# A change to a kernel

A Trainium2 kernel in raw Bass. Each change is traced through the code before it is run; then its result is given, and at the end why.

## The inputs

From the reference program:

~~~python
kernel_name = 'mk_seq_postln_d1_jaxref_r8_8d3795'
~~~

The reference program's inputs, by name, type and shape:

~~~text
L0_attn_x: float32 [8, 512, 128]
L0_attn_Wq_down: float32 [128, 1024]
L0_attn_Wk_down: float32 [128, 1024]
L0_attn_Wv_down: float32 [128, 1024]
L0_attn_Wq_up_c: float32 [64, 4]
L0_attn_Wq_up_e: float32 [64, 4]
L0_attn_Wk_up_c: float32 [64, 4]
L0_attn_Wk_up_e: float32 [64, 4]
L0_attn_Wv_up: float32 [64, 8]
L0_attn_Wc: float32 [128, 128]
L0_ffn_weight: float32 [128, 128]
L0_ffn_bias: float32 [128]
~~~

## The kernel

This version passes the check below. Parts that the changes do not touch are left out, as marked.

~~~python
from contextlib import ExitStack
import concourse.bass as bass
from concourse import mybir
F32 = mybir.dt.float32
BF16 = mybir.dt.bfloat16
I32 = mybir.dt.int32
ACT = mybir.ActivationFunctionType
ALU = mybir.AluOpType
AX = mybir.AxisListType
P = 128
NB, T, C = 8, 512, 128
H, L = 16, 64
DH = C // H
DE = DH // 2
TB = T // P
HG = 4
GROUPS = H // HG
# ... lines 18 to 24 stand in the diff
EPS_LN = 1e-5
FP6_MAX = 7.5
EPS_MX = 1e-30
MAGIC = 1.5 * 2 ** 20
NEG_BIG = -3.0e38
# ... lines 30 to 37 stand in the diff
    return not isinstance(b, int) or 0 <= b < NB
def is_group(n):
# ... lines 40 to 46 stand in the diff
    if what == "mT":
# ... lines 48 to 54 stand in the diff
        i -= 1
        if i < 0:
            i, b = len(uses) - 1, b - 1
            if isinstance(b, int) and b < -2:
                return None
        g, _, what = uses[i]
        if use_happens(what, b, g):
            return what, use_count(what, b, g)
def reached(eng, sem, count):
    if not isinstance(count, int) or count > 0:
        eng.wait_ge(sem, count)
def settle(eng, sem):
    eng.sem_inc(sem, 1)
def all_steps(eng, step):
    for b in range(-2, 2):
        step(b, b % 2)
    with eng.Fori(1, 3) as it:
        step(it * 2, 0)
# ... lines 73 to 80 stand in the diff
        def ps(name, shape, dt=F32):
            return ctx.enter_context(nc.psum_tensor(name, shape, dt))
        def sem(name):
# ... lines 84 to 97 stand in the diff
        neg_max = [sb(f"neg_max{i}", [P, HG, TB]) for i in range(2)]
        max_rest = sb("max_rest", [P, HG * TB])
# ... lines 100 to 104 left out
        yT = sb("yT", [P, T])
# ... lines 106 to 115 left out
        amax = sb("amax", [P, TB * NQ])
        mx_scale = sb("mx_scale", [P, TB * NQ])
        mx_inv = sb("mx_inv", [P, TB * NQ])
        t_q = sb("t_q", [P, T])
        pow2 = sb("pow2", [P, T])
        c_even = sb("c_even", [P, T])
        c_odd = sb("c_odd", [P, T])
        r_even = sb("r_even", [P, T])
        r_odd = sb("r_odd", [P, T])
        xq = sb("xq", [P, T])
        xqT = sb("xqT", [P, T])
        ident = sb("ident", [P, P])
# ... lines 128 to 176 stand in the diff
        e_mid_ready = sem("e_mid_ready")
# ... lines 178 to 180 left out
        sq_ready = sem("sq_ready")
        sq_taken = sem("sq_taken")
# ... lines 183 to 187 left out
        sk_ready = sem("sk_ready")
        exp_ready = sem("exp_ready")
        diag_cleared = sem("diag_cleared")
# ... lines 191 to 211 left out
        settled = sem("settled")
# ... lines 213 to 228 stand in the diff
                sp.wait_ge(c_parts_ready, b + 1)
# ... lines 230 to 246 left out
            def copy_rows(b, par):
# ... lines 248 to 253 left out
                for j in range(PARTS):
                    for i in range(1, PARTS):
                        sp.dma_start(k_stack[par][j * w + i * DH:j * w + (i + 1) * DH, :, :],
                                     k_stack[par][j * w:j * w + DH, :, :]).then_inc(rows_copied, 16)
            def step(b, par):
# ... lines 259 to 269 stand in the diff
                            sp.dma_start(x_res[:], x[b - 1].rearrange("(a p) c -> p a c", p=P)) \
# ... lines 271 to 294 left out
            all_steps(sp, step)
# ... lines 296 to 344 stand in the diff
                elif what == "mT":
                    pe.wait_ge(max_parts_ready, n + 2)
                    settle(pe, settled)
                    mm = pe.transpose(mT_ps, max_parts[(g + 1) % 2][:, :], ident_bf[:])
# ... lines 349 to 353 left out
                elif what == "yT":
                    pe.wait_ge(bank_taken["oT"], GROUPS * b)
                    for t in range(TB):
                        mm = pe.transpose(misc[:, t * P:(t + 1) * P],
# ... lines 358 to 364 stand in the diff
                elif what == "xqT":
                    pe.wait_ge(xq_ready, b)
                    for t in range(TB):
                        mm = pe.transpose(misc[:, t * P:(t + 1) * P], xq[:, t * C:(t + 1) * C], ident[:])
# ... lines 369 to 373 left out
                mm.then_inc(bank_ready[what], 1)
            def query_scores(m, g, s, b, par):
                h0 = HG * ((g + 2) % GROUPS)
# ... lines 377 to 384 stand in the diff
                    qb, heads = 1, [h0 + 2 * (s - 8), h0 + 2 * (s - 8) + 1]
                else:
# ... lines 387 to 478 stand in the diff
                                act.wait_ge(consts_set, 1)
# ... lines 480 to 488 left out
                        if (g, s) == (1, 5) and is_batch(b - 1):
                            act.wait_ge(bank_ready["yT"], b)
                            reached(act, bank_ready["attn"], b - 1)
                            nc.scalar.activation(yT[:], misc[:], ACT.Copy).then_inc(bank_taken["yT"], 1)
                        if (g, s) == (3, 6) and is_batch(b - 1):
# ... lines 494 to 500 stand in the diff
            all_steps(act, step)
        @block.vector
        def _(dve):
            links = [0]
            def link(ins):
                links[0] += 1
                ins.then_inc(w_step, 1)
                dve.wait_ge(w_step, links[0])
# ... lines 509 to 517 left out
            def normalise(i, dst, src, b, done):
                dve.wait_ge(ln_rstd[i], b + 1)
                for t in range(TB):
                    ins = nc.vector.tensor_scalar(dst[:, t, :], src[:, t, :], mean_var[i][:, t, 0:1],
                                                  rstd[i][:, t:t + 1], ALU.subtract, ALU.mult)
                ins.then_inc(done, 1)
# ... lines 524 to 587 stand in the diff
                o = misc[:].rearrange("p (t j v) -> p t j v", t=TB, j=HG)
                reached(dve, bank_taken["oT"], n)
                nc.vector.reciprocal(inv_sum[:, :, :], o[:, :, :, DH]).then_inc(inv_sum_ready, 1)
# ... lines 591 to 593 left out
                nc.vector.tensor_tensor(y[:, :, HG * g:HG * (g + 1), :], o[:, :, :, 0:DH],
                                        inv_sum[:, :, :].unsqueeze(3).to_broadcast([P, TB, HG, DH]),
                                        ALU.mult).then_inc(bank_taken["oT"], 1)
# ... lines 597 to 624 stand in the diff
                            dve.wait_ge(bank_ready["attn"], b)
# ... lines 626 to 669 left out
                        if (g, s) == (3, 10):
                            dve.wait_ge(bank_taken["ffn"], b)
                            ln_statistics(1, r2, b - 1)
# ... lines 673 to 684 stand in the diff
            pool.memset(neg_mask[:], 0.0).then_inc(zeros_set, 1)
            pool.wait_ge(zeros_set, 3)
# ... lines 687 to 691 left out
            for i in range(2):
                pool.memset(v_aug[i][:], 0.0).then_inc(zeros_set, 1)
# ... lines 694 to 700 stand in the diff
                for g in range(GROUPS):
                    n = GROUPS * b + g
                    pr = probs[g % 2]
                    for s in range(SLOTS):
                        if s == 0 and is_group(n + 1):
                            m, i = n + 1, (g + 1) % 2
# ... lines 707 to 713 stand in the diff
                            pool.wait_ge(max_hi_ready, m + 1)
                            nc.gpsimd.tensor_tensor(max_rest[:], nm, mp[:, 0:w], ALU.subtract) \
# ... lines 716 to 718 left out
                            cast(mp[:, w:2 * w], max_rest[:]).then_inc(max_mid_ready, 1)
# ... lines 720 to 734 stand in the diff
                              .then_inc(diag_cleared, 1)
                            pool.wait_ge(exp_ready, KTILES * (n + 1))
# ... lines 737 to 741 left out
                        for i, gs, ok, cnt in ((1, (0, 0), is_batch(b - 2), b - 1), (0, (2, 0), is_batch(b - 1), b)):
                            if (g, s) == gs and ok:
# ... lines 744 to 747 left out
                                pool.wait_ge(ln_var_eps[i], cnt)
                                nc.gpsimd.tensor_tensor(rstd[i][:], var_eps[i][:], neg_half[:], ALU.pow) \
# ... lines 750 to 756 stand in the diff
                                cast(cp[:, 1, :], c_rest[:]).then_inc(c_mid_ready, 1)
                                pool.wait_ge(c_mid_ready, cnt)
# ... lines 759 to 766 stand in the diff
                            if (g, s) == (1, 3):
                                pool.wait_ge(e_rot_ready, cnt)
# ... lines 769 to 779 left out
                            if (g, s) == (1, 8):
                                pool.wait_ge(e_mid_ready, cnt)
                                nc.gpsimd.tensor_tensor(ep[:, 2, :], e_rest[:], ep[:, 1, :], ALU.subtract) \
# ... lines 783 to 788 stand in the diff
                                                        bias_sb[:, :].unsqueeze(1).to_broadcast([P, TB, C]),
                                                        ALU.add).then_inc(x1b_ready, 1)
# ... lines 791 to 803 left out
                            if (g, s) == (3, 4):
                                pool.wait_ge(q_ready, b)
                                reached(pool, bank_ready["xqT"], b - 1)
                                nc.gpsimd.tensor_tensor(
                                    xq[:].rearrange("p (n k) -> p n k", k=QB),
                                    t_q[:].rearrange("p (n k) -> p n k", k=QB),
# ... lines 810 to 837 stand in the diff
    out = nc.dram_tensor("out_0_dram", (NB, T, C), _mybir.dt.float32, kind="ExternalOutput").ap()
    build(nc, *args, out)
    r = _run(nc, [arrays], core_ids=[0])
    return r.results[0]["out_0_dram"]
~~~

## The check

Each version is built for the chip and then run in the instruction-level simulator with its race detector on. The run must end, and the outputs must be finite and agree with the reference within bounds. A version can fail by a data race, a semaphore race, a deadlock, NaN or inf, wrong values, a read of memory that it has not written, or a refusal by the build. The simulator fills memory that was never written with NaN and refuses most reads of bytes that still belong to an earlier tile.

## Change 1, to the kernel above

~~~diff
--- before.py
+++ after.py
@@ -18,7 +18,8 @@
 PARTS = 3
 STACK = PARTS * PARTS * DH
 SLOTS = 11
-KTILES = 5
+QTILES = 6
+KTILES = 10
 VW = 32
 QB = 32
 NQ = C // QB
@@ -30,8 +31,8 @@
 TWO_ONES = 1.0 + 0x3F80 / 2 ** 23
 SCALE = float(DH) ** -0.5
 def misc_uses():
-    return [(0, 3, "mT"), (0, 5, "xT"), (0, 7, "projC"), (0, 9, "projE"), (0, 10, "oT"),
-            (1, 1, "projR"), (1, 3, "mT"), (1, 4, "v"), (1, 5, "yT"), (1, 7, "attn"), (1, 10, "oT"),
+    return [(0, 3, "mT"), (0, 5, "projC"), (0, 7, "projE"), (0, 9, "projR"), (0, 10, "oT"),
+            (1, 1, "v"), (1, 3, "mT"), (1, 5, "yT"), (1, 7, "attn"), (1, 10, "oT"),
             (2, 3, "mT"), (2, 10, "oT"),
             (3, 3, "mT"), (3, 6, "xqT"), (3, 8, "ffn"), (3, 10, "oT")]
 def is_batch(b):
@@ -40,7 +41,7 @@
     return not isinstance(n, int) or 0 <= n < NB * GROUPS
 def use_count(what, b, g):
     n = GROUPS * b + g
-    return {"xT": b + 3, "projC": b + 3, "projE": b + 3, "projR": b + 3, "v": b + 2,
+    return {"projC": b + 3, "projE": b + 3, "projR": b + 3, "v": b + 2,
             "yT": b, "attn": b, "xqT": b, "ffn": b, "mT": n + 2, "oT": n}[what]
 def use_happens(what, b, g):
     n = GROUPS * b + g
@@ -48,7 +49,7 @@
         return is_group(n + 1)
     if what == "oT":
         return is_group(n - 1)
-    return is_batch(b + {"xT": 2, "projC": 2, "projE": 2, "projR": 2, "v": 1}.get(what, -1))
+    return is_batch(b + {"projC": 2, "projE": 2, "projR": 2, "v": 1}.get(what, -1))
 def use_before(b, i):
     uses = misc_uses()
     while True:
@@ -73,8 +74,7 @@
         step(it * 2 + 1, 1)
     for b in range(6, NB + 2):
         step(b, b % 2)
-def build(nc, x, wq_down, wk_down, wv_down, wq_up_c, wq_up_e, wk_up_c, wk_up_e, wv_up, wc, ffn_w, ffn_b,
-          cos_tab, sin_tab, out):
+def build(nc, x, xT_dram, downT, up, wc, ffn_w, ffn_b, rotary, out):
     with ExitStack() as ctx:
         def sb(name, shape, dt=F32):
             return ctx.enter_context(nc.sbuf_tensor(name, shape, dt))
@@ -84,14 +84,14 @@
             return ctx.enter_context(nc.semaphore(name))
         q_stack = [sb(f"q_stack{i}", [P, H, T], BF16) for i in range(2)]
         k_stack = [sb(f"k_stack{i}", [P, H, T], BF16) for i in range(2)]
-        probs = [sb(f"probs{i}", [P, KTILES, 1024]) for i in range(2)]
+        probs = [sb(f"probs{i}", [P, HG + 1, 1024]) for i in range(2)]
         v_aug = [sb(f"v_aug{i}", [P, TB, H, VW]) for i in range(2)]
-        x_in = [sb(f"x_in{i}", [P, TB, C]) for i in range(2)]
         xT = [sb(f"xT_{i}", [P, T]) for i in range(2)]
         c_parts = [sb(f"c_parts{i}", [P, PARTS, T], BF16) for i in range(2)]
         e_parts = [sb(f"e_parts{i}", [P, PARTS, T], BF16) for i in range(2)]
         c_rest = sb("c_rest", [P, T])
         e_cos = sb("e_cos", [P, T])
+        r_sb = sb("r_sb", [P, T])
         e_sin = sb("e_sin", [P, T])
         e_rot = sb("e_rot", [P, T])
         e_rest = sb("e_rest", [P, T])
@@ -128,49 +128,43 @@
         ident_bf = sb("ident_bf", [P, P], BF16)
         neg_mask = sb("neg_mask", [P, HG, P], BF16)
         neg_half = sb("neg_half", [P, TB])
-        cos_sb = sb("cos_sb", [P, T])
-        sin_sb = sb("sin_sb", [P, T])
-        up_sb = sb("up_sb", [P, 4 * DE + DH])
-        up_q = sb("up_q", [P, 3, DE, 2])
-        up_k = sb("up_k", [P, 3, DE, 2])
-        up_v = sb("up_v", [P, 2, DH])
+        rotary_sb = sb("rotary_sb", [P, 2, T])
+        cos_sb, sin_sb = rotary_sb[:, 0, :], rotary_sb[:, 1, :]
+        up_sb = sb("up_sb", [P, 2 * 3 * DE * 2 + 2 * DH])
         w_cer = sb("w_cer", [P, 3, C])
         w_v = sb("w_v", [P, C])
         wc_sb = sb("wc_sb", [P, C])
         ffn_in = sb("ffn_in", [P, C])
         ffn_wT = sb("ffn_wT", [P, C])
         bias_sb = sb("bias_sb", [P, C])
-        w_down = probs[0][:, 0:3, :]
         w_downT = probs[1][:, 0:3, :]
-        sq_ps = [ps(f"sq_ps{i}", [P, T]) for i in range(2)]
-        sk_ps = [ps(f"sk_ps{i}", [P, 1024]) for i in range(2)]
+        sq_ps = [ps(f"sq_ps{i}", [P, 2, T]) for i in range(2)]
+        sk_ps = [ps(f"sk_ps{i}", [P, T]) for i in range(2)]
         o_ps = ps("o_ps", [P, T])
         misc = ps("misc", [P, T])
         mT_ps = misc[0:PARTS * HG * TB, 0:P // 2].bitcast(BF16)
-        uses = ["xT", "projC", "projE", "projR", "v", "yT", "attn", "xqT", "ffn", "mT", "oT"]
+        uses = ["projC", "projE", "projR", "v", "yT", "attn", "xqT", "ffn", "mT", "oT"]
         bank_ready = {u: sem(f"{u}_ready") for u in uses}
         bank_taken = {u: sem(f"{u}_taken") for u in uses}
-        w_loaded = {k: sem(f"w_loaded_{k}") for k in ("down", "up", "late")}
+        w_loaded = {k: sem(f"w_loaded_{k}") for k in ("qk", "v", "up", "rotary", "late")}
         ffn_loaded = sem("ffn_loaded")
         ones_set = sem("ones_set")
         consts_set = sem("consts_set")
+        idents_zeroed = sem("idents_zeroed")
         zeros_set = sem("zeros_set")
-        up_zeroed = sem("up_zeroed")
-        up_set = sem("up_set")
-        wT_ready = sem("wT_ready")
-        wT_taken = sem("wT_taken")
         w_fused = sem("w_fused")
         w_fused_sb = sem("w_fused_sb")
         ffn_q_ready = sem("ffn_q_ready")
         ffn_wT_ready = sem("ffn_wT_ready")
         ffn_wT_sb = sem("ffn_wT_sb")
         w_step = sem("w_step")
-        x_loaded = sem("x_loaded")
+        xT_loaded = sem("xT_loaded")
         x_res_loaded = sem("x_res_loaded")
         c_hi_ready = sem("c_hi_ready")
         c_rest_ready = sem("c_rest_ready")
         c_mid_ready = sem("c_mid_ready")
         c_parts_ready = sem("c_parts_ready")
+        e_sin_ready = sem("e_sin_ready")
         e_rot_ready = sem("e_rot_ready")
         e_hi_ready = sem("e_hi_ready")
         e_rest_ready = sem("e_rest_ready")
@@ -213,16 +207,15 @@
         block = ctx.enter_context(nc.Block())
         @block.sync
         def _(sp):
-            for i, w in enumerate((wq_down, wk_down, wv_down)):
-                sp.dma_start(w_down[:, i, :], w).then_inc(w_loaded["down"], 16)
-            for half in range(2):
-                rows = slice(half * L, half * L + L)
-                for i, w in enumerate((wq_up_c, wq_up_e, wk_up_c, wk_up_e)):
-                    sp.dma_start(up_sb[rows, i * DE:(i + 1) * DE], w).then_inc(w_loaded["up"], 16)
-                sp.dma_start(up_sb[rows, 4 * DE:], wv_up).then_inc(w_loaded["up"], 16)
+            w_view = downT.rearrange("w (g p) c -> w p g c", p=P)
+            sp.dma_start(up_sb[:], up).then_inc(w_loaded["up"], 16)
+            for i in range(3):
+                sp.dma_start(w_downT[:, i, :].rearrange("p (g c) -> p g c", c=C), w_view[i]) \
+                  .then_inc(w_loaded["qk" if i < 2 else "v"], 16)
+                if i == 1:
+                    sp.dma_start(xT[0][:], xT_dram[0]).then_inc(xT_loaded, 16)
+                    sp.dma_start(rotary_sb[:], rotary).then_inc(w_loaded["rotary"], 16)
             sp.dma_start(ffn_in[:], ffn_w).then_inc(ffn_loaded, 16)
-            sp.dma_start(cos_sb[:], cos_tab).then_inc(w_loaded["late"], 16)
-            sp.dma_start(sin_sb[:], sin_tab).then_inc(w_loaded["late"], 16)
             sp.dma_start(wc_sb[:], wc).then_inc(w_loaded["late"], 16)
             sp.dma_start(bias_sb[:], ffn_b.partition_broadcast(P)).then_inc(w_loaded["late"], 16)
             def place_rows(b, par):
@@ -259,11 +252,10 @@
                 for g in range(GROUPS):
                     n = GROUPS * b + g
                     if g == 0:
-                        if is_batch(b + 2):
-                            reached(sp, bank_ready["xT"], b + 2)
+                        if is_batch(b + 2) and not (isinstance(b, int) and b == -2):
+                            reached(sp, bank_ready["v"], b + 1)
                             settle(sp, settled)
-                            sp.dma_start(x_in[par][:], x[b + 2].rearrange("(a p) c -> p a c", p=P)) \
-                              .then_inc(x_loaded, 16)
+                            sp.dma_start(xT[par][:], xT_dram[b + 2]).then_inc(xT_loaded, 16)
                         if is_batch(b - 1):
                             reached(sp, bank_taken["attn"], b - 1)
                             settle(sp, settled)
@@ -296,49 +288,43 @@
             sp.wait_ge(out_stored, 16 * NB)
         @block.tensor
         def _(pe):
-            banks = [sk_ps[0][:, 0:T], sk_ps[0][:, T:], sk_ps[1][:, 0:T], sk_ps[1][:, T:],
-                     sq_ps[0][:], sq_ps[1][:]]
-            pe.wait_ge(zeros_set, 2)
-            pe.wait_ge(w_loaded["down"], 16 * 3)
-            for k in range(6):
-                for i in range(4):
-                    c0 = (k % 2) * T + i * P
-                    mm = pe.transpose(banks[k][:, i * P:(i + 1) * P], w_down[:, k // 2, c0:c0 + P], ident[:])
-                mm.then_inc(wT_ready, 1)
-            pe.wait_ge(up_set, 1)
-            pe.wait_ge(wT_taken, 6)
+            pe.wait_ge(w_loaded["up"], 16)
+            pe.wait_ge(w_loaded["qk"], 32)
             cer = misc[:, 0:3 * C].rearrange("p (k s d h) -> p k s d h", k=3, s=2, h=H)
-            for i, (up, half) in enumerate(((up_q, 0), (up_k, 1))):
+            w = 3 * DE * 2
+            for i in range(2):
+                up_i = up_sb[:, i * w:(i + 1) * w].rearrange("p (k d h) -> p k d h", k=3, h=2)
                 for pair in range(H // 2):
-                    pe.matmul(cer[:, :, half, :, 2 * pair:2 * pair + 2],
-                              w_downT[:, i, pair * P:(pair + 1) * P], up[:, :, :, :],
-                              start=True, stop=True, skip_group_check=True)
+                    mm = pe.matmul(cer[:, :, i, :, 2 * pair:2 * pair + 2],
+                                   w_downT[:, i, pair * P:(pair + 1) * P], up_i,
+                                   start=True, stop=True, skip_group_check=True)
+            mm.then_inc(w_fused, 1)
+            pe.wait_ge(w_loaded["v"], 16)
             for pair in range(H // 2):
                 mm = pe.matmul(o_ps[:, 2 * DH * pair:2 * DH * (pair + 1)],
-                               w_downT[:, 2, pair * P:(pair + 1) * P],
-                               up_v[:, :, :].rearrange("p a d -> p (a d)"),
+                               w_downT[:, 2, pair * P:(pair + 1) * P], up_sb[:, 2 * w:],
                                start=True, stop=True, skip_group_check=True)
             mm.then_inc(w_fused, 1)
-            pe.wait_ge(ffn_q_ready, 1)
-            pe.transpose(sq_ps[0][:, 0:C], xq[:, 0:C], ident[:]).then_inc(ffn_wT_ready, 1)
-            pe.wait_ge(w_fused_sb, 2)
-            pe.wait_ge(ffn_wT_sb, 1)
+            def linear_weight():
+                pe.wait_ge(zeros_set, 2)
+                pe.wait_ge(ffn_q_ready, 1)
+                pe.transpose(sq_ps[0][:, 0, 0:C], xq[:, 0:C], ident[:]).then_inc(ffn_wT_ready, 1)
+                pe.wait_ge(ffn_wT_sb, 1)
             def use_misc(i, b, par):
                 g, _, what = misc_uses()[i]
                 n = GROUPS * b + g
                 before = use_before(b, i)
                 if before is not None:
                     pe.wait_ge(bank_taken[before[0]], before[1])
-                if what == "xT":
-                    pe.wait_ge(x_loaded, 16 * (b + 3))
-                    for t in range(TB):
-                        mm = pe.transpose(misc[:, t * P:(t + 1) * P], x_in[par][:, t, :], ident[:])
-                elif what in ("projC", "projE", "projR"):
+                if what in ("projC", "projE", "projR"):
                     kind = ("projC", "projE", "projR").index(what)
-                    pe.wait_ge(bank_taken["xT"], b + 3)
+                    pe.wait_ge(xT_loaded, 16 * (b + 3))
+                    if isinstance(b, int) and b == -2:
+                        pe.wait_ge(w_fused_sb, 1)
                     mm = pe.matmul(misc[:], w_cer[:, kind, :], xT[par][:], start=True, stop=True)
                 elif what == "v":
-                    pe.wait_ge(bank_taken["xT"], b + 2)
+                    if isinstance(b, int) and b == -1:
+                        pe.wait_ge(w_fused_sb, 2)
                     for t in range(TB):
                         mm = pe.matmul(misc[:, t * C:(t + 1) * C], xT[1 - par][:, t * P:(t + 1) * P], w_v[:],
                                        start=True, stop=True)
@@ -358,7 +344,7 @@
                                           y[:, t, :, :].rearrange("p h d -> p (h d)"), ident[:])
                 elif what == "attn":
                     pe.wait_ge(bank_taken["yT"], b)
-                    pe.wait_ge(w_loaded["late"], 16 * 4)
+                    pe.wait_ge(w_loaded["late"], 16 * 2)
                     for t in range(TB):
                         mm = pe.matmul(misc[:, t * C:(t + 1) * C], yT[:, t * P:(t + 1) * P], wc_sb[:],
                                        start=True, stop=True)
@@ -377,8 +363,10 @@
                 q, k = q_stack[par], k_stack[par]
                 if s == 0 and g == 2:
                     pe.wait_ge(rows_copied, (PARTS - 1 + PARTS * (PARTS - 1)) * 16 * (b + 1))
-                reached(pe, sq_taken, SLOTS * m + s - 1)
-                ps_t = sq_ps[(g + s) % 2]
+                tile = s // 2
+                if s % 2 == 0:
+                    reached(pe, sq_taken, QTILES * m + tile - 1)
+                bank = sq_ps[tile % 2][:, s % 2, :]
                 if s < 8:
                     qb, heads = 3 - s // 4, [h0 + s % 4]
                 elif s < 10:
@@ -387,92 +375,96 @@
                     qb, heads = 0, list(range(h0, h0 + HG))
                 width = (qb + 1) * P
                 for i, h in enumerate(heads):
-                    pe.matmul(ps_t[:, i * width:(i + 1) * width], q[0:STACK, h, qb * P:(qb + 1) * P],
+                    pe.matmul(bank[:, i * width:(i + 1) * width], q[0:STACK, h, qb * P:(qb + 1) * P],
                               k[0:STACK, h, 0:width], start=(i == 0), stop=False, skip_group_check=True)
                 nh = len(heads)
-                diag = ps_t[:, 0:nh * width].rearrange("p (h k) -> p h k", h=nh)[:, :, qb * P:width]
-                pe.matmul(diag, ident_bf[:], neg_mask[:, 0:nh, :], start=False, stop=True,
-                          skip_group_check=True).then_inc(sq_ready, 1)
+                diag = bank[:, 0:nh * width].rearrange("p (h k) -> p h k", h=nh)[:, :, qb * P:width]
+                mm = pe.matmul(diag, ident_bf[:], neg_mask[:, 0:nh, :], start=False, stop=True,
+                               skip_group_check=True)
+                if s % 2 == 1 or s == 10:
+                    mm.then_inc(sq_ready, 1)
             def key_scores(n, g, u, par):
                 if u == 0:
                     pe.wait_ge(max_rows_placed, 16 * (n + 1))
                 reached(pe, exp_ready, KTILES * n + u - 1)
-                ps_t = sk_ps[(g + u) % 2]
+                ps_t = sk_ps[u % 2]
                 q, k = q_stack[par], k_stack[par]
                 h0 = HG * g
-                if u < 4:
-                    pieces = [(h0 + u, 0, 0), (h0 + u, 1, T), (h0 + u, 3, T + 3 * P)]
+                if u >= 8:
+                    pieces = [(h0 + 2 * (u - 8) + i, 2, 2 * P * i) for i in range(2)]
+                elif u % 2 == 0:
+                    pieces = [(h0 + u // 2, 0, 0)]
                 else:
-                    pieces = [(h0 + i, 2, 2 * P * i) for i in range(HG)]
+                    pieces = [(h0 + u // 2, 1, 0), (h0 + u // 2, 3, 3 * P)]
                 for h, kb, col in pieces:
                     mm = pe.matmul(ps_t[:, col:col + T - kb * P], k[:, h, kb * P:(kb + 1) * P],
                                    q[:, h, kb * P:T], start=True, stop=True, skip_group_check=True)
                 mm.then_inc(sk_ready, 1)
-            def weigh_values(n, g, i, b, par):
-                kb = (0, 1, 3, 2)[i]
-                if i == 0:
+            turns = {1: [(0, 0, 256)], 2: [(0, 256, 512)], 4: [(1, 128, 384)], 5: [(1, 384, 512), (3, 384, 512)],
+                     7: [(2, 256, 512)]}
+            cleared = {1: 2, 2: 2, 4: 2, 5: 3, 7: 4}
+            def weigh_values(n, g, s, b, par):
+                if s == 1:
                     reached(pe, o_taken, n)
                     if g == 0:
                         pe.wait_ge(bank_taken["v"], b + 1)
-                pe.wait_ge(diag_cleared, 4 * n + (2, 2, 3, 4)[i])
+                pe.wait_ge(diag_cleared, 4 * n + cleared[s])
                 pr = probs[g % 2]
-                for j in range(HG):
-                    if kb == 2:
-                        p_t = pr[:, 4, 2 * P * j:2 * P * (j + 1)]
-                    else:
-                        col = (0, T, None, T + 3 * P)[kb]
-                        p_t = pr[:, j, col:col + T - kb * P]
-                    mm = pe.matmul(o_ps[VW * j:VW * (j + 1), kb * P:T], v_aug[par][:, kb, HG * g + j, :], p_t,
-                                   start=(i == 0), stop=(i == 3), skip_group_check=True)
-                if i == 3:
+                for kb, q0, q1 in turns[s]:
+                    for j in range(HG):
+                        if kb == 2:
+                            p_t = pr[:, HG, 2 * P * j:2 * P * (j + 1)]
+                        else:
+                            col = (0, T - P, None, T)[kb]
+                            p_t = pr[:, j, col + q0:col + q1]
+                        mm = pe.matmul(o_ps[VW * j:VW * (j + 1), q0:q1], v_aug[par][:, kb, HG * g + j, :],
+                                       p_t, start=(s == 1), stop=(s == 7), skip_group_check=True)
+                if s == 7:
                     mm.then_inc(o_ready, 1)
             def step(b, par):
                 for g in range(GROUPS):
                     n = GROUPS * b + g
+                    if isinstance(n, int) and n == -2:
+                        linear_weight()
                     for s in range(SLOTS):
                         if is_group(n + 2):
                             query_scores(n + 2, g, s, b + (g >= 2), par if g < 2 else 1 - par)
-                        if is_group(n) and s % 2 == 0 and s < 10:
-                            key_scores(n, g, s // 2, par)
-                        if is_group(n - 1) and s % 2 == 1 and s < 8:
-                            weigh_values(n - 1, (g - 1) % GROUPS, s // 2, b if g else b - 1,
-                                         par if g else 1 - par)
+                        if is_group(n) and s < KTILES:
+                            key_scores(n, g, s, par)
+                        if is_group(n - 1) and s in turns:
+                            weigh_values(n - 1, (g - 1) % GROUPS, s, b if g else b - 1, par if g else 1 - par)
                         for i, (ug, us, what) in enumerate(misc_uses()):
                             if (ug, us) == (g, s) and use_happens(what, b, g):
                                 use_misc(i, b, par)
             all_steps(pe, step)
         @block.scalar
         def _(act):
-            for k in (0, 2, 4):
-                act.wait_ge(wT_ready, k + 1)
-                src = (sk_ps[0][:, 0:T], None, sk_ps[1][:, 0:T], None, sq_ps[0][:])[k]
-                nc.scalar.activation(w_downT[:, k // 2, (k % 2) * T:(k % 2 + 1) * T], src, ACT.Copy) \
-                  .then_inc(wT_taken, 1)
             act.wait_ge(w_fused, 1)
             nc.scalar.activation(w_cer[:, :, :].rearrange("p k c -> p (k c)"), misc[:, 0:3 * C], ACT.Copy) \
               .then_inc(w_fused_sb, 1)
+            act.wait_ge(w_fused, 2)
             nc.scalar.activation(w_v[:], o_ps[:, 0:C], ACT.Copy).then_inc(w_fused_sb, 1)
             def step(b, par):
                 for g in range(GROUPS):
                     n = GROUPS * b + g
                     for s in range(SLOTS):
-                        if is_group(n) and s % 2 == 0 and s < 10:
-                            u = s // 2
-                            act.wait_ge(sk_ready, KTILES * n + u + 1)
-                            if u == 0:
+                        if is_group(n) and s < KTILES:
+                            act.wait_ge(sk_ready, KTILES * n + s + 1)
+                            if s == 0:
                                 reached(act, o_ready, n - 1)
-                            nc.scalar.activation(probs[g % 2][:, u, :], sk_ps[(g + u) % 2][:, :], ACT.Exp,
-                                                 scale=SCALE).then_inc(exp_ready, 1)
+                            half = s % 2 * T
+                            nc.scalar.activation(probs[g % 2][:, s // 2, half:half + T], sk_ps[s % 2][:],
+                                                 ACT.Exp, scale=SCALE).then_inc(exp_ready, 1)
+                        if (g, s) == (0, 9) and is_batch(b + 2):
+                            act.wait_ge(bank_ready["projR"], b + 3)
+                            reached(act, e_sin_ready, b + 2)
+                            nc.scalar.activation(r_sb[:], misc[:], ACT.Copy).then_inc(bank_taken["projR"], 1)
                         if (g, s) == (0, 5) and is_batch(b + 2):
-                            act.wait_ge(bank_ready["xT"], b + 3)
-                            reached(act, bank_ready["v"], b + 1)
-                            nc.scalar.activation(xT[par][:], misc[:], ACT.Copy).then_inc(bank_taken["xT"], 1)
-                        if (g, s) == (0, 7) and is_batch(b + 2):
                             act.wait_ge(bank_ready["projC"], b + 3)
                             reached(act, rows_placed, 4 * PARTS * 16 * (b + 1))
                             nc.scalar.activation(c_parts[par][:, 0, :], misc[:], ACT.Copy) \
                               .then_inc(c_hi_ready, 1)
-                        if (g, s) == (1, 4) and is_batch(b + 1):
+                        if (g, s) == (1, 1) and is_batch(b + 1):
                             act.wait_ge(bank_ready["v"], b + 2)
                             reached(act, o_ready, GROUPS * b)
                             if isinstance(b, int) and b == -1:
@@ -494,7 +486,7 @@
                             act.wait_ge(bank_ready["xqT"], b)
                             reached(act, bank_ready["ffn"], b - 1)
                             nc.scalar.activation(xqT[:], misc[:], ACT.Copy).then_inc(bank_taken["xqT"], 1)
-                        if s == 7 and is_group(n - 1):
+                        if s == 8 and is_group(n - 1):
                             act.wait_ge(o_ready, n)
                             reached(act, bank_ready["oT"], n - 2)
                             nc.scalar.activation(o_sb[(g + 1) % 2][:], o_ps[:], ACT.Copy).then_inc(o_taken, 1)
@@ -524,64 +516,43 @@
             for i in range(2):
                 ins = nc.vector.memset(k_stack[i][64:128, :, :].bitcast(F32), TWO_ONES)
             ins.then_inc(ones_set, 1)
-            dve.wait_ge(up_zeroed, 3)
-            dve.wait_ge(w_loaded["up"], 16 * 10)
-            for hh in range(2):
-                rows = slice(hh * L, hh * L + L)
-                for up, c0 in ((up_q, 0), (up_k, 2 * DE)):
-                    nc.vector.tensor_copy(up[rows, 0, :, hh], up_sb[rows, c0:c0 + DE])
-                    nc.vector.tensor_copy(up[rows, 1, :, hh], up_sb[rows, c0 + DE:c0 + 2 * DE])
-                    e = up_sb[rows, c0 + DE:c0 + 2 * DE].rearrange("p (i two) -> p i two", two=2)
-                    r = up[rows, 2, :, hh].rearrange("p (i two) -> p i two", two=2)
-                    nc.vector.tensor_copy(r[:, :, 0], e[:, :, 1])
-                    nc.vector.tensor_copy(r[:, :, 1], e[:, :, 0])
-                ins = nc.vector.tensor_copy(up_v[rows, hh, :], up_sb[rows, 4 * DE:])
-            ins.then_inc(up_set, 1)
-            for k in (1, 3, 5):
-                dve.wait_ge(wT_ready, k + 1)
-                src = (None, sk_ps[0][:, T:], None, sk_ps[1][:, T:], None, sq_ps[1][:])[k]
-                nc.vector.tensor_copy(w_downT[:, k // 2, (k % 2) * T:(k % 2 + 1) * T], src) \
-                  .then_inc(wT_taken, 1)
-            dve.wait_ge(ffn_loaded, 16)
-            blocks = lambda a: a[:, 0:C].rearrange("p (n k) -> p n k", k=QB)
-            per_block = lambda a: a[:, 0:NQ].unsqueeze(2).to_broadcast([P, NQ, QB])
-            link(nc.vector.tensor_reduce(amax[:, 0:NQ], blocks(ffn_in), AX.X, ALU.max,
-                                         apply_absolute_value=True))
-            link(nc.vector.tensor_scalar(mx_scale[:, 0:NQ], amax[:, 0:NQ], 1.0 / FP6_MAX, EPS_MX,
-                                         ALU.mult, ALU.max))
-            link(nc.vector.reciprocal(mx_inv[:, 0:NQ], mx_scale[:, 0:NQ]))
-            link(nc.vector.tensor_tensor(blocks(t_q), blocks(ffn_in), per_block(mx_inv), ALU.mult))
-            link(nc.vector.tensor_scalar(pow2[:, 0:C].bitcast(I32), t_q[:, 0:C].bitcast(I32), 0x7F800000, None,
-                                         ALU.bitwise_and))
-            link(nc.vector.tensor_scalar(c_even[:, 0:C], pow2[:, 0:C], 1.0, MAGIC, ALU.max, ALU.mult))
-            link(nc.vector.tensor_scalar(c_odd[:, 0:C], pow2[:, 0:C], 1.0, MAGIC + 0.125, ALU.max, ALU.mult))
-            link(nc.vector.tensor_tensor(r_even[:, 0:C], t_q[:, 0:C], c_even[:, 0:C], ALU.add))
-            link(nc.vector.tensor_tensor(r_odd[:, 0:C], t_q[:, 0:C], c_odd[:, 0:C], ALU.add))
-            link(nc.vector.tensor_tensor(r_even[:, 0:C], r_even[:, 0:C], c_even[:, 0:C], ALU.subtract))
-            link(nc.vector.tensor_tensor(r_odd[:, 0:C], r_odd[:, 0:C], c_odd[:, 0:C], ALU.subtract))
-            link(nc.vector.tensor_tensor(t_q[:, 0:C], r_even[:, 0:C], r_odd[:, 0:C], ALU.min))
-            nc.vector.tensor_tensor(blocks(xq), blocks(t_q), per_block(mx_scale), ALU.mult) \
-              .then_inc(ffn_q_ready, 1)
-            dve.wait_ge(ffn_wT_ready, 1)
-            nc.vector.tensor_copy(ffn_wT[:], sq_ps[0][:, 0:C]).then_inc(ffn_wT_sb, 1)
-            dve.wait_ge(w_loaded["late"], 16 * 4)
+            def quantise_linear_weight():
+                dve.wait_ge(ffn_loaded, 16)
+                blocks = lambda a: a[:, 0:C].rearrange("p (n k) -> p n k", k=QB)
+                per_block = lambda a: a[:, 0:NQ].unsqueeze(2).to_broadcast([P, NQ, QB])
+                link(nc.vector.tensor_reduce(amax[:, 0:NQ], blocks(ffn_in), AX.X, ALU.max,
+                                             apply_absolute_value=True))
+                link(nc.vector.tensor_scalar(mx_scale[:, 0:NQ], amax[:, 0:NQ], 1.0 / FP6_MAX, EPS_MX,
+                                             ALU.mult, ALU.max))
+                link(nc.vector.reciprocal(mx_inv[:, 0:NQ], mx_scale[:, 0:NQ]))
+                link(nc.vector.tensor_tensor(blocks(t_q), blocks(ffn_in), per_block(mx_inv), ALU.mult))
+                link(nc.vector.tensor_scalar(pow2[:, 0:C].bitcast(I32), t_q[:, 0:C].bitcast(I32), 0x7F800000, None,
+                                             ALU.bitwise_and))
+                link(nc.vector.tensor_scalar(c_even[:, 0:C], pow2[:, 0:C], 1.0, MAGIC, ALU.max, ALU.mult))
+                link(nc.vector.tensor_scalar(c_odd[:, 0:C], pow2[:, 0:C], 1.0, MAGIC + 0.125, ALU.max, ALU.mult))
+                link(nc.vector.tensor_tensor(r_even[:, 0:C], t_q[:, 0:C], c_even[:, 0:C], ALU.add))
+                link(nc.vector.tensor_tensor(r_odd[:, 0:C], t_q[:, 0:C], c_odd[:, 0:C], ALU.add))
+                link(nc.vector.tensor_tensor(r_even[:, 0:C], r_even[:, 0:C], c_even[:, 0:C], ALU.subtract))
+                link(nc.vector.tensor_tensor(r_odd[:, 0:C], r_odd[:, 0:C], c_odd[:, 0:C], ALU.subtract))
+                link(nc.vector.tensor_tensor(t_q[:, 0:C], r_even[:, 0:C], r_odd[:, 0:C], ALU.min))
+                nc.vector.tensor_tensor(blocks(xq), blocks(t_q), per_block(mx_scale), ALU.mult) \
+                  .then_inc(ffn_q_ready, 1)
             blocks4 = lambda a: a[:, :].rearrange("p (n k) -> p n k", k=QB)
             per_block4 = lambda a: a[:, :].unsqueeze(2).to_broadcast([P, TB * NQ, QB])
             x1_flat = x1[:, :, :].rearrange("p t c -> p (t c)")
-            def query_max(m, g, s):
-                dve.wait_ge(sq_ready, SLOTS * m + s + 1)
-                if s == 0:
+            def query_max(m, g, tile):
+                dve.wait_ge(sq_ready, QTILES * m + tile + 1)
+                if tile == 0:
                     reached(dve, max_parts_ready, m - 1)
-                nm, ps_t = neg_max[g % 2], sq_ps[(g + s) % 2]
-                if s < 4:
-                    dst, src = nm[:, s, 3:4], ps_t[:, 0:4 * P]
-                elif s < 8:
-                    dst, src = nm[:, s - 4, 2:3], ps_t[:, 0:3 * P]
-                elif s < 10:
-                    dst = nm[:, 2 * (s - 8):2 * (s - 8) + 2, 1]
-                    src = ps_t[:].rearrange("p (h k) -> p h k", h=2)
+                nm, ps_t = neg_max[g % 2], sq_ps[tile % 2]
+                if tile < 4:
+                    qb = 3 - tile // 2
+                    dst = nm[:, 2 * (tile % 2):2 * (tile % 2) + 2, qb]
+                    src = ps_t[:, :, 0:(qb + 1) * P]
+                elif tile == 4:
+                    dst, src = nm[:, :, 1], ps_t[:, :, :].rearrange("p a (h k) -> p (a h) k", h=2)
                 else:
-                    dst, src = nm[:, :, 0], ps_t[:].rearrange("p (h k) -> p h k", h=HG)
+                    dst, src = nm[:, :, 0], ps_t[:, 0, :].rearrange("p (h k) -> p h k", h=HG)
                 nc.vector.tensor_reduce(dst, src, AX.X, ALU.max, negate=True).then_inc(sq_taken, 1)
             def divide_by_sums(n, g, b):
                 dve.wait_ge(bank_ready["oT"], n + 1)
@@ -597,28 +568,31 @@
             def step(b, par):
                 for g in range(GROUPS):
                     n = GROUPS * b + g
+                    if isinstance(n, int) and n == -4:
+                        quantise_linear_weight()
+                    if isinstance(n, int) and n == -2:
+                        dve.wait_ge(ffn_wT_ready, 1)
+                        nc.vector.tensor_copy(ffn_wT[:], sq_ps[0][:, 0, 0:C]).then_inc(ffn_wT_sb, 1)
                     for s in range(SLOTS):
-                        if is_group(n + 2):
-                            query_max(n + 2, g, s)
+                        if is_group(n + 2) and (s % 2 == 1 or s == 10):
+                            query_max(n + 2, g, s // 2)
                         if s == 0 and is_group(n - 2):
                             divide_by_sums(n - 2, (g - 2) % GROUPS, b if g >= 2 else b - 1)
                         if (g, s) == (0, 3) and is_batch(b - 2):
                             reached(dve, out_stored, 16 * (b - 2))
                             normalise(1, out_sb, r2, b - 2, out_ready)
-                        if (g, s) == (0, 8) and is_batch(b + 2):
+                        if (g, s) == (0, 6) and is_batch(b + 2):
                             dve.wait_ge(c_hi_ready, b + 3)
                             reached(dve, c_parts_ready, b + 2)
                             nc.vector.tensor_tensor(c_rest[:], misc[:], c_parts[par][:, 0, :], ALU.subtract) \
                               .then_inc(bank_taken["projC"], 1)
-                        if (g, s) == (0, 10) and is_batch(b + 2):
+                        if (g, s) == (0, 8) and is_batch(b + 2):
                             dve.wait_ge(bank_ready["projE"], b + 3)
+                            if isinstance(b, int) and b == -2:
+                                dve.wait_ge(w_loaded["rotary"], 16)
                             reached(dve, e_rot_ready, b + 2)
-                            nc.vector.tensor_tensor(e_cos[:], misc[:], cos_sb[:], ALU.mult) \
+                            nc.vector.tensor_tensor(e_cos[:], misc[:], cos_sb, ALU.mult) \
                               .then_inc(bank_taken["projE"], 1)
-                        if (g, s) == (1, 2) and is_batch(b + 2):
-                            dve.wait_ge(bank_ready["projR"], b + 3)
-                            nc.vector.tensor_tensor(e_sin[:], misc[:], sin_sb[:], ALU.mult) \
-                              .then_inc(bank_taken["projR"], 1)
                         if not is_batch(b - 1):
                             continue
                         if (g, s) == (1, 8):
@@ -673,12 +647,9 @@
             all_steps(dve, step)
         @block.gpsimd
         def _(pool):
-            pool.memset(ident[:], 0.0).then_inc(up_zeroed, 1)
-            pool.memset(ident_bf[:], 0.0).then_inc(up_zeroed, 1)
-            pool.memset(up_q[:], 0.0)
-            pool.memset(up_k[:], 0.0)
-            pool.memset(up_v[:], 0.0).then_inc(up_zeroed, 1)
-            pool.wait_ge(up_zeroed, 3)
+            pool.memset(ident[:], 0.0).then_inc(idents_zeroed, 1)
+            pool.memset(ident_bf[:], 0.0).then_inc(idents_zeroed, 1)
+            pool.wait_ge(idents_zeroed, 2)
             for t in (ident, ident_bf):
                 pool.affine_select(out=t[:], in_=t[:], compare_op=ALU.not_equal, fill=1.0, base=0,
                                    pattern=[[-1, P]], channel_multiplier=1).then_inc(zeros_set, 1)
@@ -694,7 +665,6 @@
             pool.wait_ge(zeros_set, 5)
             pool.memset(v_aug[0][:, :, :, DH:DH + 1], 1.0)
             pool.memset(v_aug[1][:, :, :, DH:DH + 1], 1.0).then_inc(consts_set, 1)
-            pool.wait_ge(w_loaded["late"], 16 * 4)
             def cast(dst, src):
                 return nc.gpsimd.tensor_scalar(dst, src, 1.0, 0.0, ALU.mult, ALU.add)
             def step(b, par):
@@ -707,7 +677,7 @@
                             nm = neg_max[i][:, :, :].rearrange("p h t -> p (h t)")
                             mp = max_parts[i]
                             w = HG * TB
-                            pool.wait_ge(sq_taken, SLOTS * (m + 1))
+                            pool.wait_ge(sq_taken, QTILES * (m + 1))
                             reached(pool, bank_ready["mT"], m - 1)
                             settle(pool, settled)
                             cast(mp[:, 0:w], nm).then_inc(max_hi_ready, 1)
@@ -720,15 +690,15 @@
                             pool.wait_ge(max_mid_ready, m + 1)
                             nc.gpsimd.tensor_tensor(mp[:, 2 * w:], max_rest[:], mp[:, w:2 * w], ALU.subtract) \
                               .then_inc(max_parts_ready, 1)
-                        if is_group(n) and s in (3, 7):
-                            h = (s - 3) // 2
-                            pool.wait_ge(exp_ready, KTILES * n + h + 2)
+                        if is_group(n) and s in (4, 8):
+                            h = (s - 4) // 2
+                            pool.wait_ge(exp_ready, KTILES * n + 2 * h + 4)
                             settle(pool, settled)
                             d = pr[:, h:h + 2, :].rearrange("p h (k c) -> p h k c", k=2)[:, :, :, 0:P]
                             nc.gpsimd.affine_select(out=d, in_=d, compare_op=ALU.is_ge, fill=0.0, base=0,
                                                     pattern=[[0, 2], [0, 2], [1, P]], channel_multiplier=-1) \
                               .then_inc(diag_cleared, 1)
-                        if is_group(n) and s == 9:
+                        if is_group(n) and s == 10:
                             d = pr[:, 0:4, T + 3 * P:2 * T]
                             nc.gpsimd.affine_select(out=d, in_=d, compare_op=ALU.is_ge, fill=0.0, base=0,
                                                     pattern=[[0, HG], [1, P]], channel_multiplier=-1) \
@@ -750,7 +720,7 @@
                                   .then_inc(ln_rstd[i], 1)
                         if is_batch(b + 2):
                             cnt = b + 3
-                            if (g, s) == (0, 9):
+                            if (g, s) == (0, 7):
                                 cp = c_parts[par]
                                 pool.wait_ge(bank_taken["projC"], cnt)
                                 settle(pool, settled)
@@ -759,8 +729,14 @@
                                 nc.gpsimd.tensor_tensor(cp[:, 2, :], c_rest[:], cp[:, 1, :], ALU.subtract) \
                                   .then_inc(c_parts_ready, 1)
                             ep = e_parts[par]
+                            if (g, s) == (1, 0):
+                                pool.wait_ge(bank_taken["projR"], cnt)
+                                reached(pool, e_rot_ready, cnt - 1)
+                                nc.gpsimd.tensor_tensor(e_sin[:], r_sb[:], sin_sb, ALU.mult) \
+                                  .then_inc(e_sin_ready, 1)
                             if (g, s) == (1, 2):
-                                pool.wait_ge(bank_taken["projR"], cnt)
+                                pool.wait_ge(e_sin_ready, cnt)
+                                pool.wait_ge(bank_taken["projE"], cnt)
                                 reached(pool, e_parts_ready, cnt - 1)
                                 nc.gpsimd.tensor_tensor(e_rot[:], e_cos[:], e_sin[:], ALU.add) \
                                   .then_inc(e_rot_ready, 1)
@@ -783,6 +759,8 @@
                                   .then_inc(e_parts_ready, 1)
                         if is_batch(b - 1):
                             if (g, s) == (2, 3):
+                                if isinstance(b, int) and b == 1:
+                                    pool.wait_ge(w_loaded["late"], 16 * 2)
                                 pool.wait_ge(x1_ready, b)
                                 reached(pool, bank_taken["ffn"], b - 1)
                                 nc.gpsimd.tensor_tensor(x1b[:, :, :], x1[:, :, :],
@@ -810,28 +788,46 @@
                                     mx_scale[:, :].unsqueeze(2).to_broadcast([P, TB * NQ, QB]),
                                     ALU.mult).then_inc(xq_ready, 1)
             all_steps(pool, step)
-_INS = ["L0_attn_x", "L0_attn_Wq_down", "L0_attn_Wk_down", "L0_attn_Wv_down", "L0_attn_Wq_up_c",
-        "L0_attn_Wq_up_e", "L0_attn_Wk_up_c", "L0_attn_Wk_up_e", "L0_attn_Wv_up", "L0_attn_Wc",
-        "L0_ffn_weight", "L0_ffn_bias"]
 def rotary_tables():
     import numpy as np
     inv_freq = (1.0 / 10000.0 ** (np.arange(0, DE, 2, dtype=np.float32) / np.float32(DE))).astype(np.float32)
     freqs = np.arange(T, dtype=np.float32)[:, None] * inv_freq[None, :]
     emb = np.concatenate((freqs, freqs), axis=-1)
     cos, sin = np.cos(emb).T, np.sin(emb).T * np.array([-1, 1] * (DE // 2), np.float32)[:, None]
-    rows = [np.ascontiguousarray(np.tile(np.repeat(t, H, axis=0), (2, 1)), dtype=np.float32) for t in (cos, sin)]
-    return rows
+    rows = [np.tile(np.repeat(t, H, axis=0), (2, 1)) for t in (cos, sin)]
+    return np.ascontiguousarray(np.stack(rows, axis=1), dtype=np.float32)
+def paired_up(inputs):
+    import numpy as np
+    swap = np.arange(DE).reshape(-1, 2)[:, ::-1].reshape(-1)
+    up = np.zeros((2, L, 2 * 3 * DE * 2 + 2 * DH), np.float32)
+    for hh in range(2):
+        qk = up[hh, :, :2 * 3 * DE * 2].reshape(L, 2, 3, DE, 2)
+        for i, name in enumerate("qk"):
+            e = inputs[f"L0_attn_W{name}_up_e"]
+            for kind, w in enumerate((inputs[f"L0_attn_W{name}_up_c"], e, e[:, swap])):
+                qk[:, i, kind, :, hh] = w
+        up[hh, :, 2 * 3 * DE * 2 + hh * DH:2 * 3 * DE * 2 + (hh + 1) * DH] = inputs["L0_attn_Wv_up"]
+    return up.reshape(2 * L, -1)
 def kernel(**inputs):
     import numpy as _np
     import concourse.bacc as _bacc
     from concourse import mybir as _mybir
     from concourse.bass_utils import run_bass_kernel_spmd as _run
+    inputs = {k: _np.asarray(v) for k, v in inputs.items()}
     nc = _bacc.Bacc("TRN2", target_bir_lowering=False, num_devices=1)
+    named = {
+        "x": inputs["L0_attn_x"],
+        "xT": inputs["L0_attn_x"].transpose(0, 2, 1),
+        "downT": _np.stack([inputs[f"L0_attn_W{n}_down"].T for n in "qkv"]),
+        "up": paired_up(inputs),
+        "wc": inputs["L0_attn_Wc"],
+        "ffn_w": inputs["L0_ffn_weight"],
+        "ffn_b": inputs["L0_ffn_bias"],
+        "rotary": rotary_tables(),
+    }
     arrays, args = {}, []
-    named = [(name, _np.ascontiguousarray(inputs[name])) for name in _INS]
-    cos, sin = rotary_tables()
-    named += [("cos", cos), ("sin", sin)]
-    for name, a in named:
+    for name, a in named.items():
+        a = _np.ascontiguousarray(a)
         arrays[f"in_{name}_dram"] = a
         args.append(nc.dram_tensor(f"in_{name}_dram", a.shape, _mybir.dt.from_np(a.dtype),
                                    kind="ExternalInput").ap())
~~~

### Trace

1. The hunks, in order.
   - Constants: `QTILES = 6`, `KTILES = 10`. `misc_uses` drops "xT" and moves the projections and v earlier.
   - Tensors: `probs` becomes [P, 5, 1024] through `HG + 1`. `x_in` goes, `r_sb` arrives, `rotary_sb` and the packed `up_sb` arrive. `sq_ps` becomes two banks each and `sk_ps` one bank each.
   - SP: loads `up`, `downT`, `xT`, `rotary` directly.
   - PE: fusion without transposes, `linear_weight`, `query_scores` in pairs, `key_scores` in ten tiles, `weigh_values` in turns.
   - ACT: exp per half, `r_sb` copy, o copy at s == 8.
   - DVE: weight quantising moved to n == -4, `query_max` in six tiles.
   - Pool: diagonal slots 4, 8, 10, and `e_sin` on Pool.
   - Host: transposed inputs.

2. PSUM space. `sq_ps` 2×2 banks, `sk_ps` 2×1, `o_ps` 1, `misc` 1: eight banks. Before, it was 2×1 + 2×2 + 1 + 1, also eight. SBUF drops `x_in` (4 KiB), the ups and a few more, and adds `r_sb` (2 KiB); it shrinks.

3. Startup. `w_view[i]` is [p, g, c] with P=128 and H·L = 1024 rows, so g = 8. `w_downT[:, i, :]` is 1024 wide, split (8,128). Element (p,g,c) is downT row g·128+p, so columns `pair*P` hold the lhsT for one head pair, K = 128 rows (2 heads × 64). `up_i` is [128, 3, 4, 2] with DE = 4, since DH = 8: N = 3·4·2 = 24 against out `cer[:, :, i, :, 2p:2p+2]` of (3,4,2). Misc 3C = 384 = 3·2·4·16. This agrees. `paired_up` width is 48 + 16 = 64, and `up_sb` has 48 + 16. v: `up_sb[:, 48:]` is 16 = 2·DH. The `qk` reshape is of a slice of `up[hh]`: shape (64,48) with row stride 64 splits its last axis, which stays a view, so the assignments reach `up`. `swap` indices [1,0,3,2] match the old r.

4. Does `w_fused` keep its meaning? PE increments at qk and at v; ACT waits 1 then 2. PE completes matmuls in order. The first `w_cer` copy reads misc while PE writes `o_ps`, another bank. `w_fused_sb` 1 comes from the first ACT copy, 2 from the second. projC at b = -2 waits 1, so misc is not overwritten before the copy. `o_ps` is first rewritten by `weigh_values` at n = 1 (b=0); v at b = -1 waits for 2. Closed.

5. `w_downT` lies in `probs[1]`. Its first exp write is at n = 1, in b = 0. ACT waits `sk_ready`, which PE increments after the fusion matmuls, in program order. Closed. NaN columns: `probs[g%2][:, s//2, half]` with s < 10 fills all 5 rows.

6. `xT`. SP loads batch 0 into `xT[0]` at startup, count 16. b = -1 waits `bank_ready["v"]` ≥ 0 (skipped by `reached`) and loads `xT[1]`, count 32. At b = 0, `xT[0]` is reloaded for batch 2: the v of batch 0 ran at b = -1, where `use_count` is b+2 = 1, and SP waits b+1 = 1. The projections of batch 0 ran earlier on PE at b = -2. The par of b = -1 is 1; v there reads `xT[0]`. Closed. Do two loads overlap on `xT_loaded`? Load for b = -1 can be issued while the startup load is in flight: startup `xT_loaded` += 16 and then b = -1 `xT_loaded` += 16 with no wait between. At b = -2, PE waits `xT_loaded` ≥ 16. SP in b = -2 is skipped by the new condition; what does SP wait on before b = -1's load? `reached(sp, "v", 0)` emits nothing.

7. Follow that. Between them SP's program has the remaining weight DMAs, then step(-2); the `place_rows`/`copy_rows` calls stand partly in unprinted lines 230–294. These would place batch 0's rows (c_parts count b+1: `sp.wait_ge(c_parts_ready, b + 1)`). `c_parts_ready` b+1 is ≥ 1 for b = 0, so `place_rows(b, ...)` is called with the batch number. ACT's `rows_placed` wait at step b is `4*PARTS*16*(b+1)` for overwriting parts of batch b+2 with the same parity, so batch b's placement must have ended: count per batch, index from zero. Batch 0's placement therefore needs parts made at step -2. Whether SP calls it in step -2 (with b+2) or in step -1 (with b+1), and whether before or after the g == 0 load, stands in left-out lines. Group 0's `query_scores` runs with m = n+2 = 0 at n = -2, in step -1 at g = 2, and waits `rows_copied` at g == 2 for 8·16·(b+1) with b = 0. In step -1 the g == 0 load precedes any other work of that step. If placement sits in step -1, nothing printed orders the startup load before the second. The Trainium skill's page on DMA says that two DMAs in flight sharing one semaphore can let a wait pass before the first has landed.

8. Compare the previous `x_loaded` scheme. There the load at b = -1 waited `bank_ready["xT"] ≥ 1`, that is, PE had already consumed batch 0's load, so the wait of 16 was never ambiguous. For b = 0 the new `v ≥ 1` wait orders the third load behind PE's use of `xT[0]` in step -1, and in step -1 PE passes projection waits of 32 in slots (0,5), (0,7) and (0,9), before v (1,1). So the third onward is clean. Only the second load stays open.

9. `w_loaded["qk"]` counts two loads and is waited at 32; "late" two at 32; "rotary" 16. Full sums, closed. `e_sin` path: ACT copies misc at (0,9), waiting `e_sin_ready` b+2 before overwriting `r_sb`; Pool (1,0) waits `bank_taken["projR"]` and `e_rot_ready`; `sin_sb` is loaded with the same DMA that DVE waited on, and `e_sin` at Pool follows with `projR` taken, whose PE use waited `projE` taken by DVE after the rotary wait. Transitively ordered.

10. `sq_ps`: PE at tile t waits `sq_taken ≥ 6m+t-1`, tile t-2 drained; six is even, so parity carries across groups. DVE waits `6m+t+1`; the increments sit at odd s and at 10: six. Tile 4 pairs s = 8, 9, tile 5 only half 0. `linear_weight` uses `sq_ps[0]` at n = -2 before m = 0; PE waits `ffn_wT_sb`, while DVE quantises at n = -4 first. `xq` needs `zeros_set` for ident. No cycle: ACT needs nothing there. `ffn_wT` before the loop, closed.

11. `sk_ps`: tile u waits `exp_ready ≥ 10n+u-1`. Odd tiles write 384 + 128 = 512 columns; u 8, 9 write 256·2. Heads 2(u-8)+i land at row 4, half u%2: column 256·j. In `weigh_values`, `col` for kb 1 is T-P: q 128 maps to 512; kb 3: T+384 = 896. Turn s = 1 start covers only 0:256 in `o_ps`; start clears the bits of the bank × quadrant, and each j has its own quadrant, so later columns overwrite. Turn 2 has start False, columns 256:512 clear. Good.

12. Diagonals: slot 4 waits `exp_ready` 10n+4 (heads 0, 1), slot 8 10n+8, slot 10 10n+10 for kb 3; kb 2 stays in a left-out line but needs 10n+10, which the printed wait gives. `cleared` 2, 2, 2, 3, 4: turns 1, 2 and 4 read kb 0 and 1 of all heads, cleared by two ops. Probs reuse: ACT waits `o_ready` n-1. The o copy at s = 8 follows s = 7; "oT" at (g,10) waits taken. `o_taken` closed.

13. Misc order: v at (1,1) precedes mT at (1,3); ACT drains v at (1,1), projR at (0,9), oT by DVE at (1,0). PE at (1,1) waits oT taken by n-2's divide: DVE slot 0 of the next g. No cycle. Forecast: arithmetic and the bank counts hold; the riskiest access is the second `xT` load, which shares `xT_loaded` with the first and has no printed wait of its own. In step -1 SP issues it at g == 0, and no printed line in step -2 orders it behind PE's wait for 16, so a semaphore race is the likeliest first failure.

Verdict before the run: it fails with a semaphore race (chance of passing: 42 in 100).

### Result

The version passed the check.

## Why change 1 passed

A near version deadlocked:

~~~text
DeadlockException: Deadlock detected!
simulate(): machine quiescent with 8 timeline(s) still parked — deadlock:
  Core 0: PE waits for DVE, DVE waits for PE.
  The program has branches, so an instruction said to be still to come may never run.
  Core 0: PE is stuck at I-519 (EventSemaphore, just before kernel.py:324): projC_taken (Sem110) is 0 and must be >= 1. DVE I-4570 (TensorTensor, kernel.py:584) would add 1, but comes 2 instructions after I-4567, where DVE is stuck; 5 more instructions would add to it.
[cut]
~~~

From that version to this one (the hunks that bear on the fault; 2 others are left out):

~~~diff
--- before.py
+++ after.py
@@ -517,27 +517,25 @@
                 ins = nc.vector.memset(k_stack[i][64:128, :, :].bitcast(F32), TWO_ONES)
             ins.then_inc(ones_set, 1)
-            dve.wait_ge(ffn_loaded, 16)
-            blocks = lambda a: a[:, 0:C].rearrange("p (n k) -> p n k", k=QB)
-            per_block = lambda a: a[:, 0:NQ].unsqueeze(2).to_broadcast([P, NQ, QB])
-            link(nc.vector.tensor_reduce(amax[:, 0:NQ], blocks(ffn_in), AX.X, ALU.max,
-                                         apply_absolute_value=True))
-            link(nc.vector.tensor_scalar(mx_scale[:, 0:NQ], amax[:, 0:NQ], 1.0 / FP6_MAX, EPS_MX,
-                                         ALU.mult, ALU.max))
-            link(nc.vector.reciprocal(mx_inv[:, 0:NQ], mx_scale[:, 0:NQ]))
-            link(nc.vector.tensor_tensor(blocks(t_q), blocks(ffn_in), per_block(mx_inv), ALU.mult))
-            link(nc.vector.tensor_scalar(pow2[:, 0:C].bitcast(I32), t_q[:, 0:C].bitcast(I32), 0x7F800000, None,
-                                         ALU.bitwise_and))
-            link(nc.vector.tensor_scalar(c_even[:, 0:C], pow2[:, 0:C], 1.0, MAGIC, ALU.max, ALU.mult))
-            link(nc.vector.tensor_scalar(c_odd[:, 0:C], pow2[:, 0:C], 1.0, MAGIC + 0.125, ALU.max, ALU.mult))
-            link(nc.vector.tensor_tensor(r_even[:, 0:C], t_q[:, 0:C], c_even[:, 0:C], ALU.add))
-            link(nc.vector.tensor_tensor(r_odd[:, 0:C], t_q[:, 0:C], c_odd[:, 0:C], ALU.add))
-            link(nc.vector.tensor_tensor(r_even[:, 0:C], r_even[:, 0:C], c_even[:, 0:C], ALU.subtract))
-            link(nc.vector.tensor_tensor(r_odd[:, 0:C], r_odd[:, 0:C], c_odd[:, 0:C], ALU.subtract))
-            link(nc.vector.tensor_tensor(t_q[:, 0:C], r_even[:, 0:C], r_odd[:, 0:C], ALU.min))
-            nc.vector.tensor_tensor(blocks(xq), blocks(t_q), per_block(mx_scale), ALU.mult) \
-              .then_inc(ffn_q_ready, 1)
-            dve.wait_ge(ffn_wT_ready, 1)
-            nc.vector.tensor_copy(ffn_wT[:], sq_ps[0][:, 0, 0:C]).then_inc(ffn_wT_sb, 1)
-            dve.wait_ge(w_loaded["late"], 16 * 2)
+            def quantise_linear_weight():
+                dve.wait_ge(ffn_loaded, 16)
+                blocks = lambda a: a[:, 0:C].rearrange("p (n k) -> p n k", k=QB)
+                per_block = lambda a: a[:, 0:NQ].unsqueeze(2).to_broadcast([P, NQ, QB])
+                link(nc.vector.tensor_reduce(amax[:, 0:NQ], blocks(ffn_in), AX.X, ALU.max,
+                                             apply_absolute_value=True))
+                link(nc.vector.tensor_scalar(mx_scale[:, 0:NQ], amax[:, 0:NQ], 1.0 / FP6_MAX, EPS_MX,
+                                             ALU.mult, ALU.max))
+                link(nc.vector.reciprocal(mx_inv[:, 0:NQ], mx_scale[:, 0:NQ]))
+                link(nc.vector.tensor_tensor(blocks(t_q), blocks(ffn_in), per_block(mx_inv), ALU.mult))
+                link(nc.vector.tensor_scalar(pow2[:, 0:C].bitcast(I32), t_q[:, 0:C].bitcast(I32), 0x7F800000, None,
+                                             ALU.bitwise_and))
+                link(nc.vector.tensor_scalar(c_even[:, 0:C], pow2[:, 0:C], 1.0, MAGIC, ALU.max, ALU.mult))
+                link(nc.vector.tensor_scalar(c_odd[:, 0:C], pow2[:, 0:C], 1.0, MAGIC + 0.125, ALU.max, ALU.mult))
+                link(nc.vector.tensor_tensor(r_even[:, 0:C], t_q[:, 0:C], c_even[:, 0:C], ALU.add))
+                link(nc.vector.tensor_tensor(r_odd[:, 0:C], t_q[:, 0:C], c_odd[:, 0:C], ALU.add))
+                link(nc.vector.tensor_tensor(r_even[:, 0:C], r_even[:, 0:C], c_even[:, 0:C], ALU.subtract))
+                link(nc.vector.tensor_tensor(r_odd[:, 0:C], r_odd[:, 0:C], c_odd[:, 0:C], ALU.subtract))
+                link(nc.vector.tensor_tensor(t_q[:, 0:C], r_even[:, 0:C], r_odd[:, 0:C], ALU.min))
+                nc.vector.tensor_tensor(blocks(xq), blocks(t_q), per_block(mx_scale), ALU.mult) \
+                  .then_inc(ffn_q_ready, 1)
             blocks4 = lambda a: a[:, :].rearrange("p (n k) -> p n k", k=QB)
             per_block4 = lambda a: a[:, :].unsqueeze(2).to_broadcast([P, TB * NQ, QB])
@@ -571,4 +569,9 @@
                 for g in range(GROUPS):
                     n = GROUPS * b + g
+                    if isinstance(n, int) and n == -4:
+                        quantise_linear_weight()
+                    if isinstance(n, int) and n == -2:
+                        dve.wait_ge(ffn_wT_ready, 1)
+                        nc.vector.tensor_copy(ffn_wT[:], sq_ps[0][:, 0, 0:C]).then_inc(ffn_wT_sb, 1)
                     for s in range(SLOTS):
                         if is_group(n + 2) and (s % 2 == 1 or s == 10):
~~~

PE now runs `linear_weight()` inside the loop at `n == -2`, which is step -1, g == 2. By then PE has passed all of step -2, where projE waits for `bank_taken["projC"]` to reach 1. DVE gives that increment in its own step -2, at slot (0,6). DVE must therefore not wait for the transposed weight before its loop.

Two lines keep this right: `if isinstance(n, int) and n == -2:` followed by `dve.wait_ge(ffn_wT_ready, 1)`. They put the wait at the same n as PE's transpose, and the quantising that feeds the transpose comes earlier, at `n == -4`.

The near version had `dve.wait_ge(ffn_wT_ready, 1)` before `all_steps(dve, step)`. Its message shows PE stuck with projC_taken at 0 while needing 1, and DVE stuck at I-4567, ahead of I-4570, which would add it. I-4567 is likely that `ffn_wT_ready` wait, since DVE is said to wait for PE. The rule comes from the code: each engine meets its waits in program order, so two engines must take their mutual waits in compatible order.

The `xT_loaded` race that the trace feared did not show in the run. The printed lines show no SP wait between the two loads.

On a chip. No chip run of this version is shown, and a pass in the simulator leaves that open.

The trace in hindsight. Step 6 said flatly that the two `xT_loaded` loads have no wait between them, which the printed lines cannot show; steps 7 and 13 turned that unproved order into a forecast. They found no printed wait between the startup load and the load of step -1, and took that as a likely race. The printed lines showed no fault.

Step 10 reached the real risk but closed it with "No cycle" and "`ffn_wT` before the loop, closed". The copy stands inside the loop at `n == -2`; before the loop it would deadlock.

Step 12 is also wrong: `pool.wait_ge(exp_ready, KTILES * (n + 1))` stands after the kb 3 clear. What covers that clear is slot 8's wait, `10n + 8`, by which all four heads' rows are written.

To carry over. When setup work moves into a software-pipelined loop, place both engines' ends of each handshake on the step axis, and check that no engine waits before its loop for something the other does only after the first engine's loop has begun.
